# A change to a kernel

A Trainium2 kernel in raw Bass. Each change is traced through the code before it is run; then its result is given, and at the end why.

## The inputs

From the reference program:

~~~python
kernel_name = 'mk_flamingo_gated_d1_seqx_r4_21e41c'
~~~

The reference program's inputs, by name, type and shape:

~~~text
x: float32 [8, 256, 512]
ctx_2048: float32 [8, 256, 512]
g_xattn: float32 [1]
g_ffn: float32 [1]
L0_ffn_norm_w: float32 [512]
L0_ffn_gate_w: float32 [16, 512]
L0_ffn_gate_b: float32 [16]
L0_ffn_w1: float32 [16, 1024, 512]
L0_ffn_b1: float32 [16, 1024]
L0_ffn_w2: float32 [16, 512, 512]
L0_ffn_b2: float32 [16, 512]
~~~

## The kernel

This version passes the check below. Parts that the changes do not touch are left out, as marked.

~~~python
import math
from contextlib import ExitStack
import concourse.bass as bass
from concourse import mybir
ALU = mybir.AluOpType
ACT = mybir.ActivationFunctionType
AX = mybir.AxisListType
F32 = mybir.dt.float32
F32R = mybir.dt.float32r
# ... lines 10 to 15 stand in the diff
SIGMOID_LIMIT = 1.0 / (1.0 + math.exp(-ALPHA * LIMIT))
EPS = 1e-5
DMA = 16
PIECE = 1024
def gated_attention_moe(nc, x, ctx_k, ctx_v, gates_in, norm_w, gate_wt, gate_b, w_cat, b_cat, out):
    T, H = x.shape
    B = ctx_v.shape[0]
    S = T // B
    E = gate_b.shape[0]
    I = H
    J = S // P
    KT = H // P
    WCOLS = w_cat.shape[2]
    W1COLS = KT * 2 * I
# ... lines 30 to 34 left out
    BPE = T // P
    CAP = E * BPE
    MAXB = T * TOPK // P + E + 6
# ... lines 38 to 43 stand in the diff
            return stack.enter_context(nc.sbuf_tensor(name, shape, dt))
        def sem(name):
            return ctx.enter_context(nc.semaphore(name))
        ident = sb("ident", [P, P])
        ident_r = sb("ident_r", [P, P], F32R)
# ... lines 49 to 55 left out
        norm_w_bc = sb("norm_w_bc", [P, H])
        gate_b_bc = sb("gate_b_bc", [P, E])
        gate_wt_sb = sb("gate_wt_sb", [P, KT, E])
        iota_e = sb("iota_e", [P, E])
        iota_i = sb("iota_i", [P, E], I32)
        iota_p = sb("iota_p", [P, 1])
        tok_i = sb("tok_i", [P, PAIRS], I32)
        pad_i = sb("pad_i", [P, 1], I32)
        zeros = sb("zeros", [P, H])
        lists = sb("lists", [P, CAP + 3, 2])
# ... lines 66 to 72 stand in the diff
        raw = sb("raw", [P, WCOLS])
        w_hi = [sb("w_hi_even", [P, WCOLS], F32R), None]
# ... lines 75 to 82 stand in the diff
        up_b = sb("up_b", [P, I])
        up_s = sb("up_s", [P, I])
        up_u = sb("up_u", [P, I])
        raw_words = ExitStack()
        hid_r = sb("hid_r", [P, I], F32R, raw_words)
        raw_words.close()
        hid = sb("hid", [P, I])
        ht_hi = sb("ht_hi", [P, KT, P], F32R)
        ht_lo = sb("ht_lo", [P, KT, P], F32R)
        y_sb = sb("y_sb", [P, H])
        y_out = sb("y_out", [P, H])
        a = ExitStack()
        x_sb = sb("x_sb", [P, 4, J, H], F32, a)
        k_sb = sb("k_sb", [P, J, H], F32, a)
        v_sb = sb("v_sb", [P, KT, S], F32, a)
        q = sb("q", [P, J, H], F32, a)
        score = sb("score", [P, KT, H], F32, a)
        x1 = sb("x1", [P, J, H], F32, a)
        z = sb("z", [P, J, H], F32, a)
        base = sb("base", [P, J, H], F32, a)
        raw_words = ExitStack()
        t_sb_r = sb("t_sb_r", [P, J, H], F32R, raw_words)
        raw_words.close()
        t_sb = sb("t_sb", [P, J, H], F32, a)
        t_t = sb("t_t", [P, J, KT, P], F32, a)
# ... lines 108 to 118 left out
        top_i = sb("top_i", [P, J, 8], U32, a)
# ... lines 120 to 130 left out
        rank_i = sb("rank_i", [P, J, TOPK], I32, a)
        col_i = sb("col_i", [P, J, TOPK], I32, a)
        spread = sb("spread", [P, J, TOPK], F32, a)
        lack = sb("lack", [P, 2], F32, a)
        places = [sb(f"place{i}", [P, J, TOPK], I32, a) for i in range(3)]
        tok_f = sb("tok_f", [P, J, TOPK], F32, a)
        entries = [sb(f"entry{i}", [P, J, TOPK, 2], F32, a) for i in range(3)]
        pads = sb("pads", [P, CAP, 2], F32, a)
        n_i = sb("n_i", [P, E], I32, a)
        n_f = sb("n_f", [P, E], F32, a)
        n_end = sb("n_end", [P, E], F32, a)
        skip = sb("skip", [P, E], F32, a)
# ... lines 143 to 152 stand in the diff
        ps_s, ps_o, ps_t, ps_r = (ps[0], ps[1], ps[7]), ps[2:4], ps[4:6], ps[6]
        ps_a, ps_b, ps_y = ps[0], ps[1], ps[3]
        ps_x, ps_h, ps_g = ps[7], ps[2], ps[5]
# ... lines 156 to 170 left out
        pool_own = sem("pool_own")
        norm_ready, z_ready = sem("norm_ready"), sem("z_ready")
        radicand_ready, root_ready, q_ready = sem("radicand_ready"), sem("root_ready"), sem("q_ready")
        s_mm = [sem(f"s_mm{n}") for n in range(KT)]
        s_sig = [sem(f"s_sig{n}") for n in range(KT)]
# ... lines 176 to 178 left out
        base_out, t_out = sem("base_out"), sem("t_out")
        tt_mm, tt_ready = sem("tt_mm"), sem("tt_ready")
        logit_mm, diff_ready, sig_ready = sem("logit_mm"), sem("diff_ready"), sem("sig_ready")
        logit_read = sem("logit_read")
        chosen_ready, rank_mm, entry_ready = sem("chosen_ready"), sem("rank_mm"), sem("entry_ready")
# ... lines 184 to 195 stand in the diff
        ht_mm, ht_hi_ready, ht_ready = sem("ht_mm"), sem("ht_hi_ready"), sem("ht_ready")
        y_mm, y_ready, yo_ready = sem("y_mm"), sem("y_ready"), sem("yo_ready")
        gate_set, index_set, added = sem("gate_set"), sem("index_set"), sem("added")
# ... lines 199 to 202 left out
        out_v = out[0:T, :].rearrange("(b j p) h -> b p j h", j=J, p=P)
        t_v = t_rows[0:T, :].rearrange("(b j p) h -> b p j h", j=J, p=P)
        def wait_past(eng, s, value):
            if not isinstance(value, int) or value > 0:
                eng.wait_ge(s, value)
        def entries_of(b):
# ... lines 209 to 219 stand in the diff
                    if alone is None or share == 3:
                        with eng.Fori(start, end) as before:
                            block(e, parity, before + 1, before, False, 3)
                    else:
                        block(e, parity, start + 1, start, False, share)
                        more(e, parity, share + 1, start + 1, end)
                if alone is not None and share < 3:
                    with eng.If(end <= start):
# ... lines 228 to 245 stand in the diff
            def load_raw(e, parts):
                for k in parts:
                    c = slice(k * PER_LOAD * PIECE, (k + 1) * PER_LOAD * PIECE)
                    sp.dma_start(raw[:, c], w_cat[bass.ds(e, 1), :, c].squeeze(0)).then_inc(raw_in[k], DMA)
            def load_bias(e, parity):
                sp.dma_start(bias[:, parity, :], b_cat[bass.ds(e, 1), :].squeeze(0).partition_broadcast(P)
# ... lines 252 to 255 left out
            for dst, src in ((gate_in_sb[:], gates_in.partition_broadcast(P)),
# ... lines 257 to 259 left out
                sp.dma_start(dst, src).then_inc(const_in, DMA)
            sp.dma_start(v_sb[:], at(v_v, 0)).then_inc(v_in, DMA)
            def load_x(b):
                sp.wait_ge(x_in, DMA * b)
                sp.dma_start(x_sb[:, bass.ds(b % 4, 1)].squeeze(1), at(x_v, b)).then_inc(x_in, DMA)
            def load_k(b):
                sp.wait_ge(s_mm[KT - 1], b)
# ... lines 267 to 270 left out
            def stores(b):
                sp.wait_ge(t_ready, J * (b + 1))
                sp.dma_start(at(t_v, b), t_sb[:]).then_inc(t_out, DMA)
# ... lines 274 to 279 left out
            sp.dma_start(list_rows.rearrange("(p c) w -> p c w", p=P), pads[:]).then_inc(pads_out, DMA)
            sp.wait_ge(dve_const, 1)
            sp.dma_start(out[T:T + 2 * P, :].rearrange("(i p) h -> p i h", p=P),
                         zeros[:].unsqueeze(1).broadcast_to([P, 2, H])).then_inc(spare_out, DMA)
            load_k(1)
            load_v(1)
            sp.dma_start(t_rows[T - 3 * S:, :].rearrange("(i p) h -> p i h", p=P),
                         zeros[:].unsqueeze(1).broadcast_to([P, 3 * J + 2, H])).then_inc(spare_out, DMA)
# ... lines 288 to 308 left out
            sp.dma_start(first_list[:, 0:2, :],
                         list_rows.rearrange("(p e c) w -> p e c w", p=P, c=BPE)[:, 0:2, 0, :]).then_inc(first_in, DMA)
# ... lines 311 to 313 left out
            sp.dma_start(first_list[:, 2:3, :], list_rows.rearrange("(p c) w -> p c w", p=P)[:, 1:2, :]
                         ).then_inc(first_more, DMA)
            stores(B - 1)
# ... lines 317 to 325 stand in the diff
                    sp.wait_ge(hi_ready, NPW * (e + 1) + (k + 1) * PER_LOAD)
                    sp.wait_ge(lo_ready, NPW * (e + 1) + (k + 1) * PER_LOAD)
                    load_raw(e + 2, [k])
            raw_loads(0)
# ... lines 330 to 340 stand in the diff
        @block_.gpsimd
        def _(pool):
# ... lines 343 to 349 left out
            pool.iota(iota_i[:], pattern=[[BPE, E]], base=0, channel_multiplier=0)
            pool.iota(tok_i[:], pattern=[[P, J], [0, TOPK]], base=0, channel_multiplier=1)
            pool.iota(pad_i[:], pattern=[[0, 1]], base=T, channel_multiplier=1).then_inc(pool_const, 1)
            def scatter_entries(b, out=list_out):
                pool.wait_ge(entry_ready, b + 1)
                pool.sem_inc(pool_gate, 1)
                place, entry = entries_of(b)
                for j in range(J):
                    for k in range(TOPK):
                        pool.indirect_dma_start(
                            out=list_rows, out_offset=bass.IndirectOffsetOnAxis(
                                ap=place[:, j, k:k + 1].bitcast(U32), axis=0),
                            in_=entry[:, j, k, :], in_offset=None).then_inc(out, DMA)
# ... lines 363 to 366 left out
            def column(n):
                return pool.value_load(block_col[0:1, bass.ds(n, 1)], min_val=0, max_val=CAP + 2)
            def gather_early(k, column_of, into, landed):
                pool.tensor_copy(first_idx[:, k:k + 1], column_of).then_inc(pool_own, 1)
                pool.wait_ge(pool_own, k + 1)
                pool.sem_inc(pool_gate, 1)
                pool.indirect_dma_start(
                    out=into[:].bitcast(F32), out_offset=None, in_=t_rows,
# ... lines 375 to 403 stand in the diff
                    in_=y_out[:], in_offset=None, compute_op=ALU.add).then_inc(added, DMA)
            pool.wait_ge(first_in, DMA)
            pool.wait_ge(t_out, DMA * (B - 3))
# ... lines 407 to 414 stand in the diff
            scatter_entries(B - 2, list_late)
            scatter_entries(B - 1, list_late)
            pool.wait_ge(base_out, DMA * B)
            pool.wait_ge(list_in, DMA)
            pool.wait_ge(t_out, DMA * B)
# ... lines 420 to 444 stand in the diff
        def _(act):
            def split_hi(e, parity, k):
                c = slice(k * PIECE, (k + 1) * PIECE)
                act.wait_ge(raw_in[k // PER_LOAD], DMA * (e + 1))
                act.activation(w_hi[parity][:, c], raw[:, c], ACT.Copy).then_inc(hi_ready, 1)
# ... lines 450 to 452 left out
            def x_of(b, j):
                if isinstance(b, int):
                    return x_sb[:, b % 4, j, :]
                return x_sb[:, bass.ds(b % 4, 1), j, :].squeeze(1)
            def q_rows(b):
                act.wait_ge(norm_ready, b + 1)
                wait_past(act, s_mm[KT - 1], b)
                for j in range(J - 1 if isinstance(b, int) and b == 0 else J):
                    ins = act.activation(q[:, j, :], x_of(b, j), ACT.Identity, scale=inverse[:, 0, j:j + 1],
                                         bias=shift[:, 0, j:j + 1])
                ins.then_inc(q_ready, 1)
            def z_rows(b):
                act.wait_ge(norm_ready, b + 3)
                wait_past(act, t_ready, J * b)
                for j in range(J):
                    act.activation(z[:, j, :], x1[:, j, :], ACT.Identity, scale=inverse[:, 1, j:j + 1],
                                   bias=shift[:, 1, j:j + 1]).then_inc(z_ready, 1)
            def base_rows(b):
                wait_past(act, base_out, DMA * b)
                for j in range(J):
                    ins = act.activation(base[:, j, :], x1[:, j, :], ACT.Identity, scale=base_scale[:, j:j + 1],
                                         bias=base_shift[:, j:j + 1])
                ins.then_inc(base_ready, 1)
# ... lines 476 to 482 left out
            def turned_out(b):
                wait_past(act, logit_mm, b)
                for j in range(J):
                    act.wait_ge(tt_mm, J * b + j + 1)
# ... lines 487 to 496 left out
            sigmoids(0, range(KT))
            q_rows(1)
            act.wait_ge(ident_ready, 1)
            act.activation(ident_r[:], ident[:], ACT.Copy).then_inc(ident_r_ready, 1)
            act.wait_ge(pool_const, 3)
            act.activation(upper_r[:], upper[:], ACT.Copy)
            act.wait_ge(dve_const, 1)
            act.activation(ones_r[:], ones[:], ACT.Copy).then_inc(count_const, 1)
            def round_(b, q_row=True, pieces=()):
# ... lines 506 to 508 left out
                sigmoids(b, range(1, KT))
# ... lines 510 to 518 left out
                round_(b)
            round_(B - 3, pieces=range(0, 2))
# ... lines 521 to 529 stand in the diff
                act.activation(ht_hi[:].rearrange("p k t -> p (k t)"), ps_h[:], ACT.Copy).then_inc(ht_hi_ready, 1)
            def split_some(e, parity, share, start, end):
                if share < 3 and not (isinstance(e, int) and e == E - 1):
                    for k in range(share * SHARE + start, share * SHARE + end):
                        split_hi(e + 1, 1 - parity, k)
            def gate_of_rows(g):
                act.wait_ge(a_ready, g + 1)
                act.activation(up_s[:], up_a[:], ACT.Sigmoid, scale=ALPHA).then_inc(sg_ready, 1)
            def block(e, parity, g, before, first, share):
                hidden_turned(before)
                split_some(e, parity, share, 0, SHARE // 2)
# ... lines 541 to 546 stand in the diff
            turned_out(B - 1)
            gate_of_rows(0)
# ... lines 549 to 553 left out
                split_hi(1, 1, k)
            hidden_turned(0)
# ... lines 556 to 568 stand in the diff
                act.wait_ge(y_mm, start)
                split_some(e, parity, share, 0, SHARE)
# ... lines 571 to 577 stand in the diff
            class Own:
                def __init__(self):
# ... lines 580 to 583 left out
            def link(ins, gate=False):
                own.k += 1
                ins.then_inc(vec, 1)
                dve.wait_ge(vec, own.base + own.k)
                if gate:
                    dve.sem_inc(dve_gate, 1)
# ... lines 590 to 592 left out
            def x_of(b, j):
                if isinstance(b, int):
                    return x_sb[:, b % 4, j, :]
                return x_sb[:, bass.ds(b % 4, 1), j, :].squeeze(1)
            def norm_stats(which, src, arrived=None):
                for j in range(J):
                    if arrived:
                        arrived(j)
                    ins = dve.bn_stats(stats[:, which, j, :], src(j))
                link(ins, gate=True)
                for j in range(J):
                    ins = dve.bn_aggr(mv[:, which, j, :], stats[:, which, j, :])
                link(ins)
            def q_stats(b):
                def arrived(j):
                    if isinstance(b, int) and b == 0 and j < J - 1:
# ... lines 609 to 612 left out
            def radicands():
                dve.tensor_scalar(radicand[:, 0, :], mv[:, 0, :, 1], EPS, None, ALU.add)
                link(dve.tensor_scalar(radicand[:, 1, :], mv[:, 1, :, 1], EPS, None, ALU.add))
                dve.scalar_tensor_tensor(out=radicand[:, 2, :], in0=radicand[:, 1, :], scalar=EPS,
                                         in1=mv[:, 1, :, 1], op0=ALU.mult, op1=ALU.add).then_inc(radicand_ready, 1)
            def inverses(r, only_q=False):
                dve.wait_ge(root_ready, r + 1)
                link(dve.reciprocal(inverse[:], root[:]))
                wait_past(dve, q_ready, min(r, B) if isinstance(r, int) else r)
                dve.scalar_tensor_tensor(out=shift[:], in0=mv[:, :, :, 0], scalar=-1.0, in1=inverse[:, 0:2, :],
                                         op0=ALU.mult, op1=ALU.mult).then_inc(norm_ready, 1)
# ... lines 624 to 630 left out
            def attended(b, tiles=range(J)):
                wait_past(dve, base_ready, b)
                for j in tiles:
# ... lines 634 to 636 left out
                    ins = dve.bn_stats(stats[:, 1, j, :], x1[:, j, :])
                if J - 1 not in tiles:
                    return
                dve.sem_inc(x1_ready, 1)
                link(ins, gate=True)
                for j in range(J):
                    ins = dve.bn_aggr(mv[:, 1, j, :], stats[:, 1, j, :])
                link(ins)
            def token_rows(b):
                wait_past(dve, t_out, DMA * b)
                wait_past(dve, tt_mm, J * b)
                for j in range(J):
                    dve.wait_ge(z_ready, J * b + j + 1)
                    dve.scalar_tensor_tensor(out=t_sb[:, j, :], in0=z[:, j, :], scalar=rrms[:, j:j + 1],
                                             in1=norm_w_bc[:], op0=ALU.mult, op1=ALU.mult).then_inc(t_ready, 1)
            def choose(b, floor=None, experts=2):
                dve.wait_ge(logit_mm, b + 1)
# ... lines 654 to 660 left out
                dve.sem_inc(logit_read, 1)
                for j in range(J):
                    ins = dve.max(top[:, j, :], logits[:, j, :])
# ... lines 664 to 666 left out
                for j in range(J):
                    ins = dve.max_index(top_i[:, j, :], top[:, j, :], logits[:, j, :])
# ... lines 669 to 675 left out
            def weigh(b):
# ... lines 677 to 680 left out
                link(dve.tensor_reduce(den[:], ex[:], AX.X, ALU.add))
                link(dve.reciprocal(den[:], den[:]))
                place, entry = entries_of(b)
                if entry is entries[0]:
                    wait_past(dve, list_out, DMA * PAIRS * b)
                dve.scalar_tensor_tensor(out=entry[:, :, :, 1], in0=ex[:], scalar=tanh_g[:, 1:2],
                                         in1=den[:].unsqueeze(2).broadcast_to([P, J, TOPK]),
                                         op0=ALU.mult, op1=ALU.mult)
                dve.tensor_copy(entry[:, :, :, 0], tok_f[:])
            def enter(b):
                dve.wait_ge(rank_mm, b + 1)
                link(dve.tensor_tensor(
                    hot_rank[:], hot[:], ps_r[:, J * E:2 * J * E].rearrange("p (j e) -> p j e", j=J)
                    .unsqueeze(2).broadcast_to([P, J, TOPK, E]), ALU.mult))
                link(dve.tensor_reduce(rank[:], hot_rank[:], AX.X, ALU.add))
                dve.scalar_tensor_tensor(out=spread[:], in0=rank[:], scalar=float(CAP), in1=top_f[:],
                                         op0=ALU.mult, op1=ALU.add)
                link(dve.tensor_copy(rank_i[:], rank[:]))
                link(dve.tensor_scalar(col_i[:], rank_i[:], P.bit_length() - 1, None, ALU.logical_shift_right))
                dve.scalar_tensor_tensor(out=entries_of(b)[0][:], in0=col_i[:], scalar=float(1 - P * CAP),
                                         in1=spread[:], op0=ALU.mult, op1=ALU.add).then_inc(entry_ready, 1)
                dve.tensor_scalar(tok_f[:], tok_f[:], float(S), None, ALU.add)
                for j in range(J):
                    ins = dve.tensor_tensor(carry[:], carry[:].bitcast(F32), chosen[:, j, :].bitcast(F32), ALU.add)
                    if j < J - 1:
                        link(ins)
                ins.then_inc(carry_ready, 1)
            def split_lo(e, parity, k):
                c = slice(k * PIECE, (k + 1) * PIECE)
                dve.wait_ge(hi_ready, NPW * e + k + 1)
                dve.tensor_tensor(w_lo[parity][:, c], raw[:, c], w_hi[parity][:, c].bitcast(F32), ALU.subtract
                                  ).then_inc(lo_ready, 1)
# ... lines 713 to 718 stand in the diff
                two = pads[:].rearrange("p (c two) w -> p c two w", two=2)
# ... lines 720 to 732 stand in the diff
                q_stats(b)
                radicands()
                inverses(b, only_q=True)
                if b == 0:
                    dve.tensor_scalar(q[:, J - 1, :], x_of(0, J - 1), mv[:, 0, J - 1, 0:1], inverse[:, 0, J - 1:J],
                                      ALU.subtract, ALU.mult).then_inc(q_tile_ready, 1)
# ... lines 739 to 742 left out
            link(dve.tensor_scalar(minus_tanh[:], tanh_g[:], -1.0, None, ALU.mult))
# ... lines 744 to 761 left out
            with dve.Fori(3, B - 3) as b:
                own.next_round(dve.snap(b * links + (start - 2 * links)))
                round_(b)
                assert own.k == links, own.k
            own.next_round(start + (B - 5) * links)
            round_(B - 3, pieces=range(0, 2))
# ... lines 768 to 776 stand in the diff
                                  ht_hi[:].rearrange("p k t -> p (k t)").bitcast(F32), ALU.subtract
# ... lines 778 to 792 stand in the diff
                dve.wait_ge(b_mm, g + 1)
                dve.scalar_tensor_tensor(out=up_b[:], in0=ps_b[:], scalar=1.0, in1=bias[:, parity, I:2 * I],
                                         op0=ALU.add, op1=ALU.add).then_inc(b_read, 1)
# ... lines 796 to 798 left out
            def mix_rows(g):
                dve.wait_ge(sg_ready, g + 1)
                link(dve.scalar_tensor_tensor(out=up_u[:], in0=up_s[:], scalar=SIGMOID_LIMIT, in1=up_b[:],
                                              op0=ALU.min, op1=ALU.mult))
                dve.wait_ge(a_ready, g + 1)
                dve.scalar_tensor_tensor(out=hid[:], in0=up_a[:], scalar=LIMIT, in1=up_u[:],
# ... lines 805 to 814 stand in the diff
                mix_rows(g)
                out_rows(before, 1 - parity if first else parity)
# ... lines 817 to 848 left out
            hidden_lo(0)
# ... lines 850 to 859 left out
            hidden_lo(1)
# ... lines 861 to 867 left out
            hidden_lo(2)
            rows_lo(3)
            dve.wait_ge(count_mm, 1)
            link(dve.tensor_scalar(n_f[:], ps_r[:, 0:E], float(P - 1), None, ALU.add))
            link(dve.tensor_copy(n_i[:], n_f[:]))
            link(dve.tensor_scalar(n_i[:], n_i[:], P.bit_length() - 1, None, ALU.logical_shift_right))
            link(dve.tensor_copy(n_f[:], n_i[:]))
# ... lines 875 to 881 stand in the diff
            link(dve.scalar_tensor_tensor(out=passed[:], in0=n_end[:], scalar=iota_p[:, 0:1], in1=n_f[:],
                                          op0=ALU.is_le, op1=ALU.mult))
            link(dve.tensor_reduce(col_p[:], passed[:, 0:E - 1], AX.X, ALU.add))
# ... lines 885 to 890 stand in the diff
            rows_lo(4)
# ... lines 892 to 897 stand in the diff
            hidden_lo(last)
            out_rows(last, (E - 1) % 2)
        @block_.tensor
        def _(pe):
            def scores(b, ns):
                for n in ns:
                    if n == 0:
                        pe.wait_ge(q_ready, b + 1)
                        if isinstance(b, int) and b == 0:
                            pe.wait_ge(q_tile_ready, 1)
                        pe.wait_ge(k_in, DMA * (b + 1))
                    if n == 0:
                        wait_past(pe, s_sig[KT - 1], b)
                    elif n == 3:
                        pe.wait_ge(s_sig[0], b + 1)
                    for j in range(J):
                        ins = pe.matmul(ps_s[n % 3][:], q[:, j, n * P:(n + 1) * P], k_sb[:, j, :],
                                        start=j == 0, stop=j == J - 1)
                    ins.then_inc(s_mm[n], 1)
            def attend(b, j):
# ... lines 918 to 920 left out
                for n in range(KT):
                    pe.wait_ge(s_sig[n], b + 1)
                    ins = pe.matmul(ps_o[j][:], v_sb[:, n, j * P:(j + 1) * P], score[:, n, :],
                                    start=n == 0, stop=n == KT - 1)
                ins.then_inc(o_mm[j], 1)
            def turn_t(b):
                for j in range(J):
                    pe.wait_ge(t_ready, J * b + j + 1)
                    wait_past(pe, tt_ready, J * b)
                    for k in range(KT):
                        ins = pe.transpose(ps_t[j][:, k * P:(k + 1) * P].bitcast(F32R), t_sb_r[:, j, k * P:(k + 1) * P], ident_r[:])
                    ins.then_inc(tt_mm, 1)
            def router(b, total=False):
# ... lines 934 to 937 left out
                for j in range(J):
                    pe.wait_ge(tt_ready, J * b + j + 1)
                    for k in range(KT):
                        ins = pe.matmul(ps_r[:, j * E:(j + 1) * E], t_t[:, j, k, :], gate_wt_sb[:, k, :],
                                        start=k == 0, stop=k == KT - 1)
                ins.then_inc(logit_mm, 1)
            def ranks(b):
                pe.wait_ge(chosen_ready, b + 1)
                pe.wait_ge(carry_ready, b + 1)
                for j in range(J):
# ... lines 948 to 951 left out
                    ins = pe.matmul(o, ones_r[:], carry[:], start=False, stop=True)
                ins.then_inc(rank_mm, 1)
            scores(0, range(KT))
# ... lines 955 to 960 left out
            def round_(b, before=True):
                scores(b, [0])
                if before:
                    ranks(b - 2)
                scores(b, range(1, KT))
# ... lines 966 to 970 left out
            with pe.Fori(2, B - 2) as b:
# ... lines 972 to 993 stand in the diff
                    c = slice(col + k * step, col + k * step + 512)
                    for lhs, rhs in ((hi, wh), (hi, wl), (lo, wh)):
                        ins = pe.matmul(dst[:], lhs[:, k, :], rhs[:, c], start=n == 0, stop=n == 3 * KT - 1)
                        n += 1
# ... lines 998 to 1004 stand in the diff
                wait_past(pe, a_ready, g)
                product(ps_a, xt_hi, xt_lo, w_hi[parity], w_lo[parity], 0, 2 * I).then_inc(a_mm, 1)
            def linear_product(g, parity):
                wait_past(pe, b_read, g)
                product(ps_b, xt_hi, xt_lo, w_hi[parity], w_lo[parity], I, 2 * I).then_inc(b_mm, 1)
            def block(e, parity, g, before, first, share):
                if first:
                    pe.wait_ge(hi_ready, NPW * e + NP1)
                    pe.wait_ge(lo_ready, NPW * e + NP1)
# ... lines 1014 to 1020 stand in the diff
                    pe.wait_ge(lo_ready, NPW * (e + 1))
            def keep_clock_up(count):
                for _ in range(count):
                    pe.matmul(ps_g[:], ident_r[:], w_hi[0][:, 0:512], start=True, stop=True)
            scores(B - 2, [0])
            ranks(B - 4)
            scores(B - 2, range(1, KT))
# ... lines 1028 to 1033 left out
            scores(B - 1, range(1, KT))
# ... lines 1035 to 1037 left out
            turn_rows(0)
# ... lines 1039 to 1047 left out
            turn_rows(1)
# ... lines 1049 to 1068 left out
            turn_rows(3)
# ... lines 1070 to 1077 left out
            turn_rows(4)
            last = over_experts(pe, block)
            keep_clock_up(2)
            turn_hidden(last)
            keep_clock_up(6)
            down(last, (E - 1) % 2)
def kernel(**inputs):
# ... lines 1085 to 1089 left out
    w1 = np.asarray(inputs["L0_ffn_w1"])
    b1 = np.asarray(inputs["L0_ffn_b1"])
# ... lines 1092 to 1098 stand in the diff
        "in_x": x.reshape(B * S, H),
        "in_ctx": c.reshape(B * S, H),
# ... lines 1101 to 1103 left out
        "in_gate_wt": np.asarray(inputs["L0_ffn_gate_w"]).T,
        "in_gate_b": np.asarray(inputs["L0_ffn_gate_b"]),
        "in_w": np.concatenate([w1, w2], axis=2),
        "in_b": np.concatenate([b1, np.asarray(inputs["L0_ffn_b2"])], axis=1),
# ... lines 1108 to 1112 left out
    out = nc.dram_tensor("out_rows", [B * S + 256, H], F32, kind="ExternalOutput").ap()
    gated_attention_moe(nc, *args, out)
    r = run_bass_kernel_spmd(nc, [arrays], core_ids=[0])
    return r.results[0]["out_rows"][:B * S].reshape(B, S, H)
~~~

## The check

Each version is built for the chip and then run in the instruction-level simulator with its race detector on. The run must end, and the outputs must be finite and agree with the reference within bounds. A version can fail by a data race, a semaphore race, a deadlock, NaN or inf, wrong values, a read of memory that it has not written, or a refusal by the build. The simulator fills memory that was never written with NaN and refuses most reads of bytes that still belong to an earlier tile. The race detector takes semaphore waits and drains, with what follows from them, as order. Queue order serves between TensorE's matmuls and transposes, except in the row-tile case below; on another engine it does not order a compute instruction's write after an earlier compute instruction's read, whatever the distance. It also counts as data races, when nothing orders them, two engines on one PSUM bank and 32-partition quadrant, reads included; two matmuls from different row tiles of one tiling mode into one bank and quadrant; and two Pool instructions in which different Q7 cores both read or both write the same 16 partitions, the cores being counted from each operand's start partition. A wait on an engine's compute instruction covers its earlier compute instructions. Most reads of SBUF or PSUM bytes last written under another tensor's name are refused, padding included.

## Change 1, to the kernel above

~~~diff
--- before.py
+++ after.py
@@ -10,6 +10,9 @@
 I32 = mybir.dt.int32
 U32 = mybir.dt.uint32
 P = 128
+BANDS = 4
+BAND = P // BANDS
+EARLY = 3
 TOPK = 4
 LIMIT = 7.0
 ALPHA = 1.702
@@ -38,6 +41,7 @@
     MAXG = MAXB + 5
     PAIRS = J * TOPK
     t_rows = nc.dram_tensor("t_rows", [T + 2 * P, H], F32, kind="Internal").ap()
+    t_bands = t_rows.rearrange("t (b f) -> (t b) f", b=BANDS)
     list_rows = nc.dram_tensor("list_rows", [P * CAP, 2], F32, kind="Internal").ap()
     with ExitStack() as ctx:
         def sb(name, shape, dt=F32, stack=ctx):
@@ -66,7 +70,7 @@
         last_block = sb("last_block", [P, E], I32)
         block_col = sb("block_col", [P, MAXG + 1], I32)
         first_list = sb("first_list", [P, 3, 2])
-        gather_idx = sb("gather_idx", [P, 1], U32)
+        gather_idx = sb("gather_idx", [P, BANDS], U32)
         add_idx = sb("add_idx", [P, 1], U32)
         add_gate = sb("add_gate", [P, 1])
         first_idx = sb("first_idx", [P, 5], U32)
@@ -75,8 +79,12 @@
         w_lo = [sb("w_lo_even", [P, WCOLS], F32R), None]
         bias = sb("bias", [P, 2, 3 * H])
         xg = sb("xg", [P, H], F32R)
-        xg_second = sb("xg_second", [P, H], F32R)
-        xg_third = sb("xg_third", [P, H], F32R)
+        early_rows = ExitStack()
+        xg_second = sb("xg_second", [P, H], F32R, early_rows)
+        xg_third = sb("xg_third", [P, H], F32R, early_rows)
+        early_rows.close()
+        xt_f = sb("xt_f", [P, KT, P])
+        y_last = sb("y_last", [P, H])
         xt_hi = sb("xt_hi", [P, KT, P], F32R)
         xt_lo = sb("xt_lo", [P, KT, P], F32R)
         up_a = sb("up_a", [P, I])
@@ -143,10 +151,12 @@
         least = sb("least", [P, E], F32, a)
         passed = sb("passed", [P, E], F32, a)
         col_p = sb("col_p", [P, 1], F32, a)
+        band_i = sb("band_i", [P, 1], I32, a)
+        band = sb("band", [P, 1], F32, a)
         a.close()
         w_hi[1] = sb("w_hi_odd", [P, WCOLS], F32R)
         w_lo[1] = sb("w_lo_odd", [P, WCOLS], F32R)
-        y_last = sb("y_last", [P, H])
+        band_lists = sb("band_lists", [P, BANDS, CAP + 3, 2])
         last_idx = sb("last_idx", [P, 1], U32)
         last_gate = sb("last_gate", [P, 1])
         ps = [ctx.enter_context(nc.psum_tensor(f"bank{i}", [P, 512], F32)) for i in range(8)]
@@ -184,12 +194,15 @@
         carry_ready = sem("carry_ready")
         list_out, list_late, list_in = sem("list_out"), sem("list_late"), sem("list_in")
         first_in, first_more = sem("first_in"), sem("first_more")
+        bands_in, bands_ready, band_ready = sem("bands_in"), sem("bands_ready"), sem("band_ready")
         count_mm, col_ready, col_mm, table_ready = sem("count_mm"), sem("col_ready"), sem("col_mm"), sem("table_ready")
         pool_gate = sem("pool_gate")
         raw_in = [sem(f"raw_in{k}") for k in range(LOADS)]
         bias_in = sem("bias_in")
         hi_ready, lo_ready = sem("hi_ready"), sem("lo_ready")
         gathered, second_in, third_in = sem("gathered"), sem("second_in"), sem("third_in")
+        rows_in = sem("rows_in_left"), sem("rows_in_right")
+        turned = sem("turned_left"), sem("turned_right")
         xt_mm, xt_hi_ready, xt_ready = sem("xt_mm"), sem("xt_hi_ready"), sem("xt_ready")
         a_mm, b_mm, b_read = sem("a_mm"), sem("b_mm"), sem("b_read")
         a_ready, sg_ready, hid_ready = sem("a_ready"), sem("sg_ready"), sem("hid_ready")
@@ -209,11 +222,13 @@
             own = max(b - (B - 3), 0) if isinstance(b, int) else 0
             return places[own], entries[own]
         def rows_of(g):
-            if not isinstance(g, int):
-                return xg
             return xg_second if g in (1, 4) else xg_third if g == 2 else xg
+        def turned_of(g):
+            return ps_x[:] if isinstance(g, int) else xt_f[:].rearrange("p k t -> p (k t)")
         def at(view, b):
             return view[bass.ds(b, 1)].squeeze(0) if not isinstance(b, int) else view[b]
+        def last_of(eng, e):
+            return eng.snap(eng.value_load(last_block[0:1, e], min_val=0, max_val=MAXB - EARLY) + EARLY)
         def over_experts(eng, block, alone=None):
             def more(e, parity, share, start, end):
                 with eng.If(start < end):
@@ -228,18 +243,17 @@
                         for k in range(share, 3):
                             alone(e, parity, k, start)
             def expert(e, parity):
-                before = eng.value_load(last_block[0:1, bass.ds(e - 1, 1)], min_val=0, max_val=MAXB)
-                end = eng.value_load(last_block[0:1, bass.ds(e, 1)], min_val=0, max_val=MAXB)
+                before = last_of(eng, bass.ds(e - 1, 1))
+                end = last_of(eng, bass.ds(e, 1))
                 block(e, parity, before + 1, before, True, 0)
                 more(e, parity, 1, before + 1, end)
             eng.wait_ge(table_ready, 1)
-            end = eng.value_load(last_block[0:1, 0:1], min_val=3, max_val=MAXB)
-            more(0, 0, 3, 3, end)
+            more(0, 0, 3, EARLY, last_of(eng, slice(0, 1)))
             with eng.Fori(1, E - 1, 2) as e:
                 expert(e, 1)
                 expert(e + 1, 0)
             expert(E - 1, (E - 1) % 2)
-            return eng.value_load(last_block[0:1, E - 1:E], min_val=0, max_val=MAXB)
+            return last_of(eng, slice(E - 1, E))
         block_ = ctx.enter_context(nc.Block())
         @block_.sync
         def _(sp):
@@ -317,9 +331,15 @@
             load_second(range(4, LOADS))
             sp.wait_ge(list_late, DMA * PAIRS * 2)
             sp.dma_start(lists[:, 0:CAP, :], list_rows.rearrange("(p c) w -> p c w", p=P)).then_inc(list_in, DMA)
+            sp.wait_ge(t_out, DMA * B)
+            sp.wait_ge(tt_mm, J * B)
+            sp.wait_ge(logit_mm, B)
+            for b in range(BANDS):
+                sp.dma_start(band_lists[b * BAND:(b + 1) * BAND, :, 0:CAP, :],
+                             list_rows.rearrange("(s p c) w -> p s c w", s=BANDS, p=BAND)).then_inc(bands_in, DMA)
             sp.wait_ge(table_ready, 1)
             def expert_loads(e, parity, last_prev):
-                sp.wait_ge(y_ready, last_prev + 2)
+                sp.wait_ge(y_ready, last_prev + 1)
                 load_bias(e + 1, 1 - parity)
             def raw_loads(e):
                 for k in range(LOADS):
@@ -330,11 +350,11 @@
             with sp.Fori(1, E - 3, 2) as e:
                 for k, parity in ((0, 1), (1, 0)):
                     sp.sem_inc(sp_gate, 1)
-                    before = sp.value_load(last_block[0:1, bass.ds(e + k - 1, 1)], min_val=0, max_val=MAXB)
+                    before = last_of(sp, bass.ds(e + k - 1, 1))
                     expert_loads(e + k, parity, before)
                     raw_loads(e + k)
             for e in range(E - 3, E - 1):
-                before = sp.value_load(last_block[0:1, e - 1:e], min_val=0, max_val=MAXB)
+                before = last_of(sp, slice(e - 1, e))
                 expert_loads(e, e % 2, before)
                 if e + 2 < E:
                     raw_loads(e)
@@ -375,29 +395,35 @@
                     in_offset=bass.IndirectOffsetOnAxis(ap=first_idx[:, k:k + 1], axis=0)).then_inc(landed, DMA)
             def gather(g):
                 c = column(g + 1)
-                pool.wait_ge(gathered, DMA * (g - 3))
-                pool.sem_inc(pool_gate, 1)
-                pool.tensor_copy(gather_idx[:], lists[:, bass.ds(c, 1), 0]).then_inc(pool_own, 1)
-                pool.wait_ge(xt_mm, 4 if isinstance(g, int) and g == 5 else g)
-                pool.wait_ge(pool_own, g + 1)
-                pool.sem_inc(pool_gate, 1)
-                pool.indirect_dma_start(
-                    out=xg[:].bitcast(F32), out_offset=None, in_=t_rows,
-                    in_offset=bass.IndirectOffsetOnAxis(ap=gather_idx[:], axis=0)).then_inc(gathered, DMA)
-            def add_rows(n, listed=None):
-                if listed is None:
-                    listed = lists[:, bass.ds(column(n), 1), :].squeeze(1)
-                wait_past(pool, yo_ready, n)
+                for half in range(2):
+                    if isinstance(g, int):
+                        pool.wait_ge(xt_mm, 4)
+                        pool.wait_ge(gathered, 2 * DMA)
+                    else:
+                        pool.wait_ge(turned[half], g - 5)
+                        pool.wait_ge(rows_in[half], 2 * DMA * (g - 5))
+                    pool.sem_inc(pool_gate, 1)
+                    two = slice(2 * half, 2 * half + 2)
+                    pool.tensor_copy(gather_idx[:, two], band_lists[:, two, bass.ds(c, 1), 0].squeeze(2)
+                                     ).then_inc(pool_own, 1)
+                    pool.wait_ge(pool_own, 2 * g + (half - 4))
+                    pool.sem_inc(pool_gate, 1)
+                    for k in (2 * half, 2 * half + 1):
+                        pool.indirect_dma_start(
+                            out=xg[:, k * P:(k + 1) * P].bitcast(F32), out_offset=None, in_=t_bands,
+                            in_offset=bass.IndirectOffsetOnAxis(ap=gather_idx[:, k:k + 1], axis=0)
+                        ).then_inc(rows_in[half], DMA)
+            def listed_of(n):
+                return lists[:, bass.ds(column(n), 1), :].squeeze(1)
+            def set_gate(n, listed):
+                wait_past(pool, yo_ready, n - 1)
                 pool.tensor_copy(add_gate[:], listed[:, 1:2]).then_inc(gate_set, 1)
-                wait_past(pool, added, DMA * n)
+            def add_rows(n, listed):
+                wait_past(pool, added, DMA * (n - 1))
                 pool.sem_inc(pool_gate, 1)
                 pool.tensor_copy(add_idx[:], listed[:, 0:1]).then_inc(index_set, 1)
-                pool.wait_ge(gate_set, n + 1)
-                pool.wait_ge(y_ready, n + 1)
-                pool.sem_inc(pool_gate, 1)
-                pool.tensor_scalar(y_out[:], y_sb[:], add_gate[:, 0:1], None, ALU.mult).then_inc(yo_ready, 1)
-                pool.wait_ge(index_set, n + 1)
-                pool.wait_ge(yo_ready, n + 1)
+                pool.wait_ge(index_set, n)
+                pool.wait_ge(yo_ready, n)
                 pool.sem_inc(pool_gate, 1)
                 pool.indirect_dma_start(
                     out=out, out_offset=bass.IndirectOffsetOnAxis(ap=add_idx[:], axis=0),
@@ -407,8 +433,8 @@
             pool.wait_ge(spare_out, 2 * DMA)
             gather_early(0, first_list[:, 0:1, 0], xg, gathered)
             gather_early(1, first_list[:, 1:2, 0], xg_third, third_in)
+            set_gate(1, first_list[:, 0, :])
             scatter_entries(B - 3)
-            add_rows(0, lists[:, CAP, :])
             pool.wait_ge(first_more, DMA)
             pool.wait_ge(t_out, DMA * (B - 2))
             gather_early(2, first_list[:, 2:3, 0], xg_second, second_in)
@@ -420,25 +446,32 @@
             pool.wait_ge(xt_mm, 2)
             gather_early(3, lists[:, 2:3, 0], xg, gathered)
             add_rows(1, first_list[:, 0, :])
+            set_gate(2, lists[:, 1, :])
             gather_early(4, lists[:, 3:4, 0], xg_second, second_in)
+            pool.wait_ge(bands_ready, 1)
             pool.wait_ge(table_ready, 1)
             def block(e, parity, g, before, first, share):
-                add_rows(before)
+                listed = listed_of(g)
+                set_gate(g, listed)
                 gather(g + 2)
+                add_rows(g, listed)
             gather(5)
-            add_rows(2)
+            add_rows(2, lists[:, 1, :])
+            set_gate(3, lists[:, BPE, :])
+            add_rows(3, lists[:, BPE, :])
             last = over_experts(pool, block)
-            final = lists[:, bass.ds(column(last + 1), 1), :].squeeze(1)
+            final = listed_of(last + 1)
             pool.tensor_copy(last_gate[:], final[:, 1:2]).then_inc(last_set, 1)
             pool.tensor_copy(last_idx[:], final[:, 0:1]).then_inc(last_set, 1)
-            add_rows(last)
             pool.wait_ge(last_set, 2)
             pool.wait_ge(yl_ready, 1)
             pool.indirect_dma_start(
                 out=out, out_offset=bass.IndirectOffsetOnAxis(ap=last_idx[:], axis=0),
                 in_=y_last[:], in_offset=None, compute_op=ALU.add).then_inc(added, DMA)
-            pool.wait_ge(added, DMA * (last + 2))
-            pool.wait_ge(gathered, DMA * last)
+            pool.wait_ge(added, DMA * (last + 1))
+            for half in range(2):
+                pool.wait_ge(rows_in[half], 2 * DMA * (last - 2))
+            pool.wait_ge(gathered, 2 * DMA)
             pool.wait_ge(second_in, 2 * DMA)
             pool.wait_ge(third_in, DMA)
         @block_.scalar
@@ -521,9 +554,18 @@
             round_(B - 2, pieces=range(2, 4))
             round_(B - 1, False, pieces=range(4, NPW))
             def rows_turned(g):
-                act.wait_ge(xt_mm, g + 1)
+                if isinstance(g, int):
+                    act.wait_ge(xt_mm, g + 1)
+                else:
+                    act.wait_ge(turned[0], g - 4)
+                    act.wait_ge(turned[1], g - 4)
                 wait_past(act, b_mm, g)
-                act.activation(xt_hi[:].rearrange("p k t -> p (k t)"), ps_x[:], ACT.Copy).then_inc(xt_hi_ready, 1)
+                act.activation(xt_hi[:].rearrange("p k t -> p (k t)"), turned_of(g), ACT.Copy).then_inc(xt_hi_ready, 1)
+            def scale_rows(n):
+                act.wait_ge(gate_set, n)
+                wait_past(act, added, DMA * (n - 1))
+                act.wait_ge(y_ready, n)
+                act.activation(y_out[:], y_sb[:], ACT.Copy, scale=add_gate[:, 0:1]).then_inc(yo_ready, 1)
             act.sem_inc(ht_ready, 1)
             def hidden_turned(g):
                 act.wait_ge(ht_mm, g + 1)
@@ -541,6 +583,7 @@
                 gate_of_rows(g)
                 rows_turned(g + 1)
                 split_some(e, parity, share, SHARE // 2, SHARE)
+                scale_rows(g)
             rows_turned(0)
             roots(B + 1)
             z_rows(B - 1)
@@ -556,13 +599,20 @@
             rows_turned(2)
             gate_of_rows(1)
             hidden_turned(1)
+            scale_rows(1)
             gate_of_rows(2)
             for k in range(NP1, NPW):
                 split_hi(1, 1, k)
             hidden_turned(2)
             rows_turned(3)
             gate_of_rows(3)
+            act.wait_ge(bands_in, BANDS * DMA)
+            act.wait_ge(band_ready, 1)
+            act.activation(band_lists[:, :, 0:CAP, 0], band_lists[:, :, 0:CAP, 0], ACT.Identity,
+                           scale=float(BANDS), bias=band[:, 0:1]).then_inc(bands_ready, 1)
+            scale_rows(2)
             rows_turned(4)
+            scale_rows(3)
             def alone(e, parity, share, start):
                 if isinstance(e, int) and e == E - 1:
                     return
@@ -571,7 +621,7 @@
             last = over_experts(act, block, alone)
             hidden_turned(last)
             act.wait_ge(last_set, 1)
-            act.wait_ge(y_ready, last + 2)
+            act.wait_ge(y_ready, last + 1)
             act.activation(y_last[:], y_sb[:], ACT.Copy, scale=last_gate[:, 0:1]).then_inc(yl_ready, 1)
         @block_.vector
         def _(dve):
@@ -713,6 +763,8 @@
             def lists_and_counters():
                 dve.wait_ge(pool_const, 3)
                 dve.tensor_scalar(iota_p[:], pad_i[:], float(-T), None, ALU.add)
+                link(dve.tensor_scalar(band_i[:], pad_i[:], BAND.bit_length() - 1, None, ALU.logical_shift_right))
+                dve.tensor_scalar(band[:], band_i[:], float(-T // BAND), None, ALU.add).then_inc(band_ready, 1)
                 dve.tensor_copy(iota_e[:], iota_i[:])
                 dve.tensor_copy(tok_f[:].rearrange("p j k -> p (j k)"), tok_i[:])
                 link(dve.memset(pads[:], 0.0))
@@ -720,13 +772,10 @@
                 dve.tensor_copy(two[:, :, 0, 0], pad_i[:].broadcast_to([P, CAP // 2]))
                 dve.tensor_scalar(two[:, :, 1, 0], pad_i[:].broadcast_to([P, CAP // 2]), float(P), None, ALU.add
                                   ).then_inc(pads_ready, 1)
-                link(dve.memset(lists[:, CAP:CAP + 3, :], 0.0))
-                link(dve.tensor_copy(lists[:, CAP:CAP + 3, 0], pad_i[:].broadcast_to([P, 3])))
                 for n, col in enumerate((CAP, 0, 1, BPE)):
                     dve.memset(block_col[0:1, n:n + 1], col)
                 for e in range(E):
                     dve.memset(least[:, e:e + 1], {0: 4.0, 1: 2.0, E - 1: 2.0}.get(e, 1.0))
-                dve.memset(y_sb[:], 0.0).then_inc(y_ready, 1)
             link(dve.memset(mv[:], 1.0))
             dve.sem_inc(carry_ready, 1)
             for b in range(2):
@@ -768,9 +817,17 @@
             round_(B - 2, False, pieces=range(2, 4), floor=P)
             def rows_lo(g):
                 dve.wait_ge(xt_hi_ready, g + 1)
-                dve.tensor_tensor(xt_lo[:].rearrange("p k t -> p (k t)"), ps_x[:],
+                dve.tensor_tensor(xt_lo[:].rearrange("p k t -> p (k t)"), turned_of(g),
                                   xt_hi[:].rearrange("p k t -> p (k t)").bitcast(F32), ALU.subtract
                                   ).then_inc(xt_ready, 1)
+            def turn_half(g, half):
+                dve.wait_ge(rows_in[half], 2 * DMA * (g - 4))
+                dve.wait_ge(xt_hi_ready, g)
+                dve.wait_ge(xt_ready, g)
+                two = slice(2 * half, 2 * half + 2)
+                dve.transpose(xt_f[:].rearrange("p k (s t) -> p s k t", s=BANDS)[:, two],
+                              xg[:].bitcast(F32).rearrange("p (s t k) -> p s k t", s=BANDS, k=KT)[:, two]
+                              ).then_inc(turned[half], 1)
             def hidden_lo(g):
                 dve.wait_ge(ht_hi_ready, g + 1)
                 dve.tensor_tensor(ht_lo[:].rearrange("p k t -> p (k t)"), ps_h[:],
@@ -778,15 +835,14 @@
                                   ).then_inc(ht_ready, 1)
             def out_rows(g, parity):
                 dve.wait_ge(y_mm, g + 1)
-                dve.wait_ge(yo_ready, g + 1)
+                wait_past(dve, yo_ready, g)
                 dve.tensor_tensor(y_sb[:], ps_y[:], bias[:, parity, 2 * I:], ALU.add).then_inc(y_ready, 1)
             def split_some(e, parity, share, start, end):
                 if share < 3 and not (isinstance(e, int) and e == E - 1):
                     for k in range(share * SHARE + start, share * SHARE + end):
                         split_lo(e + 1, 1 - parity, k)
             def gate_rows(g, parity):
-                if isinstance(g, int) and g > 0:
-                    dve.wait_ge(hid_ready, g)
+                wait_past(dve, hid_ready, g)
                 dve.wait_ge(a_mm, g + 1)
                 dve.tensor_tensor(up_a[:], ps_a[:], bias[:, parity, 0:I], ALU.add).then_inc(a_ready, 1)
             def linear_rows(g, parity):
@@ -805,10 +861,12 @@
                                          op0=ALU.min, op1=ALU.mult).then_inc(hid_ready, 1)
             def block(e, parity, g, before, first, share):
                 own.next_round(dve.snap(g * links_b + (start_b - 4 * links_b)))
-                hidden_lo(before)
                 if first:
                     dve.wait_ge(bias_in, DMA * (e + 1))
                 gate_rows(g, parity)
+                turn_half(g + 1, 0)
+                hidden_lo(before)
+                turn_half(g + 1, 1)
                 linear_rows(g, parity)
                 rows_lo(g + 1)
                 clip_rows(g)
@@ -875,7 +933,7 @@
             link(dve.tensor_tensor(n_f[:], n_f[:], least[:], ALU.max))
             link(dve.tensor_tensor_scan(n_end[:], ones[:, 0:E], n_f[:], 0.0, ALU.mult, ALU.add))
             link(dve.tensor_scalar(n_end[:, 0:1], n_end[:, 0:1], 1.0, None, ALU.add))
-            link(dve.tensor_scalar(skip[:], n_end[:], -1.0, None, ALU.add))
+            link(dve.tensor_scalar(skip[:], n_end[:], -1.0 - EARLY, None, ALU.add))
             dve.tensor_copy(last_block[:], skip[:])
             link(dve.tensor_scalar(n_f[:], n_f[:], -1.0, float(BPE), ALU.mult, ALU.add))
             link(dve.tensor_scalar(n_f[:, 0:1], n_f[:, 0:1], 1.0, None, ALU.add))
@@ -885,6 +943,7 @@
             dve.scalar_tensor_tensor(out=col_p[:], in0=col_p[:], scalar=-1.0, in1=iota_p[:],
                                      op0=ALU.add, op1=ALU.add).then_inc(col_ready, 1)
             gate_rows(3, 0)
+            dve.memset(band_lists[:, :, CAP:, 0], float(T * BANDS))
             dve.wait_ge(col_mm, 1)
             dve.tensor_copy(block_col[0:1, 4:], ps_g[0:1, 3:MAXG]).then_inc(table_ready, 1)
             linear_rows(3, 0)
@@ -892,6 +951,7 @@
             clip_rows(3)
             mix_rows(3)
             out_rows(2, 1)
+            dve.wait_ge(xt_mm, 5)
             start_b = own.base + own.k
             links_b = 2
             last = over_experts(dve, block, alone)
@@ -972,22 +1032,22 @@
                 round_(b)
             def turn(dst, src):
                 for k in range(KT):
-                    c = slice(k * P, (k + 1) * P)
-                    ins = pe.transpose(dst[:, c], src[:, c], ident_r[:])
+                    ins = pe.transpose(dst[:, k * P:(k + 1) * P], src(k), ident_r[:])
                 return ins
             def turn_rows(g):
-                if isinstance(g, int) and g in (1, 4):
+                if g in (1, 4):
                     pe.wait_ge(second_in, DMA * (1 if g == 1 else 2))
-                elif isinstance(g, int) and g == 2:
+                elif g == 2:
                     pe.wait_ge(third_in, DMA)
                 else:
-                    pe.wait_ge(gathered, DMA * ({0: 1, 3: 2}.get(g, g - 2) if isinstance(g, int) else g - 2))
+                    pe.wait_ge(gathered, DMA * {0: 1, 3: 2}[g])
                 wait_past(pe, xt_ready, g)
-                turn(ps_x[:].bitcast(F32R), rows_of(g)).then_inc(xt_mm, 1)
+                rows = rows_of(g)[:].rearrange("p (f k) -> p k f", k=KT)
+                turn(ps_x[:].bitcast(F32R), lambda k: rows[:, k]).then_inc(xt_mm, 1)
             def turn_hidden(g):
                 pe.wait_ge(hid_ready, g + 1)
                 pe.wait_ge(ht_ready, g + 1)
-                turn(ps_h[:].bitcast(F32R), hid_r).then_inc(ht_mm, 1)
+                turn(ps_h[:].bitcast(F32R), lambda k: hid_r[:, k * P:(k + 1) * P]).then_inc(ht_mm, 1)
             def product(dst, hi, lo, wh, wl, col, step):
                 n = 0
                 for k in range(KT):
@@ -998,7 +1058,7 @@
                 return ins
             def down(g, parity):
                 pe.wait_ge(ht_ready, g + 2)
-                pe.wait_ge(y_ready, g + 1)
+                wait_past(pe, y_ready, g)
                 product(ps_y, ht_hi, ht_lo, w_hi[parity], w_lo[parity], W1COLS, H).then_inc(y_mm, 1)
             def gate_product(g, parity):
                 pe.wait_ge(xt_ready, g + 1)
@@ -1014,7 +1074,6 @@
                 gate_product(g, parity)
                 turn_hidden(before)
                 linear_product(g, parity)
-                turn_rows(g + 1)
                 down(before, 1 - parity if first else parity)
                 if first:
                     pe.wait_ge(hi_ready, NPW * (e + 1))
@@ -1092,7 +1151,7 @@
     w2 = np.asarray(inputs["L0_ffn_w2"])
     B, S, H = x.shape
     E, I2, _ = w1.shape
-    w1 = w1.reshape(E, I2 // 2, 2, H // 128, 128).transpose(0, 4, 3, 2, 1).reshape(E, 128, -1)
+    w1 = w1.reshape(E, I2 // 2, 2, 128, H // 128).transpose(0, 3, 4, 2, 1).reshape(E, 128, -1)
     w2 = w2.reshape(E, H, I2 // 256, 128).transpose(0, 3, 2, 1).reshape(E, 128, -1)
     b1 = b1.reshape(E, I2 // 2, 2).transpose(0, 2, 1).reshape(E, I2)
     arrays = {
~~~

### Trace

1. Hunks in order.
 - Constants `BANDS=4`, `BAND=32`, `EARLY=3`; DRAM view `t_bands`.
 - `gather_idx` gets 4 columns. `xt_f` and `y_last` lie over `xg_second` and `xg_third`.
 - `band_i`, `band` go in arena `a`; `band_lists` follows `w_lo_odd`.
 - New semaphores `bands_in`, `bands_ready`, `band_ready`, `rows_in`, `turned`.
 - `last_of`, `turned_of`; SP loads `band_lists`, and its `y_ready` count drops by one.
 - Pool: four band gathers per block, `set_gate` split from `add_rows`, scaling moved away.
 - ACT: `scale_rows`, index conversion, `rows_turned` from `xt_f`.
 - DVE: `turn_half`, a moved `hidden_lo`, memsets removed, `skip` shifted by 3.
 - PE: strided `turn_rows`, none inside blocks.
 - Host: w1 feature order.

2. Does the layout agree? The DMA gives partition 32b+p' slot s the list entry of position 32s+p'. ACT makes it token*4+b, so `t_bands` yields features 128b..128b+127 in `xg[32b+p', 128s+f]`, with f=4t+k. The Trainium skill (VectorE: DVE Perf Modes) says the DVE transpose works on separate 32×32 blocks. Block (s,k) puts `xg[32b+p', 128s+4t+k]` at `xt_f[32b+t, k, 32s+p']`, which is feature 4(32b+t)+k. Host `reshape(...,128,H//128)` gives feature 4p+k. `turn_rows` uses `"p (f k) -> p k f"`, also 4f+k. All three agree. Operands are SBUF fp32 with partition plus three free dimensions, and 32 divides every run.

3. Is the band value right? `pad_i`=T+p; shifted by 5 it is T/32+p//32, and adding `-T // BAND` leaves 0..3. Padding tokens reach T+255, so the index is at most 4(T+256)-1, the last row of `t_bands`. Columns CAP.. hold 4T, a spare row that is zeroed. In bounds.

4. Who owns the bytes of `band_lists`? With H=512, S=256, KT=4, J=2, the odd weights take 48 KiB. Arena `a` before `t_sb` is 16+4+4+4+8+4+4+4=48 KiB, so `band_lists` starts on `t_sb` and may run into `t_t`. Readers of `t_sb` are the store and the PE transpose; of `t_t`, the router. SP waits `t_out` 16B, `tt_mm` JB and `logit_mm` B. It has also passed `list_late`, which needs the last `entry_ready`. For the DVE memset of the tail, `a_mm` 4 follows `gathered` 32, whose gather Pool issued after `t_out` 16B. Ordered. Tail and body use disjoint columns, and Pool waits both `bands_ready` and `table_ready`, the latter issued by DVE after the memset. `band` is near the end of the arena.

5. `xt_f` over `xg_second`: the first write is `turn_half(5,0)`, after `dve.wait_ge(xt_mm, 5)`, so the PE has read `xg_second` for block 4. `y_last` is written only at the end, whole, by ACT. Nothing is read under an old name.

6. Gather counts. The five early copies bring `pool_own` to 5. `gather(5)` waits 6 and 7; `gather(6)` waits 8 and 9. `gather(5)` overwrites `xg` after `xt_mm` 4. `gather(6)` waits `turned` 1 and `rows_in` 32 per half, so both the earlier transpose read and the index reads are over. `turn_half(5)` waits 32, the full count of two DMAs, and no DMA of the next trip can fill it in advance. At the end gathers 5..last+2 number last-2, matching `2 * DMA * (last - 2)`.

7. Reuse of `xt_f`: `turn_half(g)` waits `xt_hi_ready` g and `xt_ready` g, which cover both readers of the former rows. `rows_turned(g)` waits both `turned` at g-4 and `b_mm` g; `rows_lo` follows `xt_hi_ready`. Closed.

8. Output numbering. `out_rows(0)` is now `y_ready` 1. `scale_rows(1)` waits `gate_set` 1 and `y_ready` 1. Block g scales g-1, with `listed_of(g)` = block_col[g], whose fixed entries 0, 1, BPE stand at 1, 2, 3. `out_rows(g)` waits `yo_ready` g. `y_out` waits `added` 16(n-1); `add_gate` waits `yo_ready` n-1. The last sum is last adds plus one, `DMA*(last+1)`. Consistent, and `lists[:,CAP..]` has no reader left, since real blocks use columns below CAP.

9. Loop bounds: with counts at their minimum, `n_end[0]`=5, stored 1, `last_of`=4, so block 4 runs. Expert 1: `n_end`=6, stored 2, last 5, so block 5. `skip` feeds only `last_block`; `passed` still reads `n_end`.

10. Deadlock at the start? Pool needs `yo_ready` 1 before `gather_early(4)`. ACT runs `scale_rows(1)` after `hidden_turned(1)`, before `gate_of_rows(2)`. It needs `out_rows(0)`; that line is left out, and the block pattern puts it after `mix_rows(1)`, before anything needing `gate_of_rows(2)`. `scale_rows(2)` needs `gate_set` 2, made before `bands_ready` is awaited. `scale_rows(3)` needs `out_rows(2)`, which needs `yo_ready` 2 and `rows_lo(4)`, served by `rows_turned(4)` just before. No cycle in the printed lines.

11. Deadlock in a middle block g? DVE's `turn_half(g+1)` needs Pool's gather from block g-1, issued ahead of `add_rows`. That gather needs `turned` g-4 from DVE block g-1 and `yo_ready` g-2 from ACT block g-2. All waits point backwards. PE's `linear_product(g)` follows `turn_hidden`, whose `hid_ready` g is old. `hidden_lo` still precedes `mix_rows`, so `hid` is safe; `gate_rows` now waits `hid_ready` g itself, which covers ACT's read of `up_a`.

12. `expert_loads` waits `last_prev + 1`, exactly `out_rows(last_prev)`, the last reader of the other bias half. `block` still has two links, since `turn_half` has none.

13. The riskiest new access is `band_lists` over `t_sb` and `t_t`, closed by SP's three waits. What remains is the left-out start sequence and how the builder treats strided F32R and fp32 DVE transposes. The forecast is a pass.

Verdict before the run: it passes the check (chance of passing: 77 in 100).

### Result

The version passed the check.

## Why change 1 passed

A near version failed with a data race:

~~~text
RaceCondition: Single-core race (core 0)
WRITE(up_a) without proper synchronization with prior op READ(up_a) which is DVE instruction #466, but this WRITE is only synchronized with DVE instructions through #465.
Prior Instruction I-3335 : DVE TensorScalarPtr wait:S[a_ready]>=4 out=[dt.float32@hid_set:[[512, 128], [1, 512]]] in=[dt.float32@up_a_set:[[512, 128], [1, 512]], 7, dt.float32@up_u_set:[[512, 128], [1, 512]]] op0=AluOpType.min reverse0=False op1=AluOpType.mult reverse1=False apply_transpose=False is_tensor_scalar_addr=False is_scalar_tensor_tensor=True is_tensor_tensor_scan=False negate_second_output=False  update:S[hid_ready]++1
[cut]
~~~

From that version to this one:

~~~diff
--- before.py
+++ after.py
@@ -843,6 +843,5 @@
                         split_lo(e + 1, 1 - parity, k)
             def gate_rows(g, parity):
-                if isinstance(g, int) and g > 0:
-                    dve.wait_ge(hid_ready, g)
+                wait_past(dve, hid_ready, g)
                 dve.wait_ge(a_mm, g + 1)
                 dve.tensor_tensor(up_a[:], ps_a[:], bias[:, parity, 0:I], ALU.add).then_inc(a_ready, 1)
~~~

The easiest place to break was `up_a` in the looped `block`. The last statement of `mix_rows` reads it, and the next `gate_rows` overwrites it, both on DVE. The check's text gives the rule: off TensorE, queue order does not order a write after an earlier read.

In the earlier kernel `gate_rows` skipped its wait when g was a register. The protection was `hidden_lo(before)`, which came first. Its `ht_hi_ready` wait follows ACT's `ht_mm` wait, and PE's `turn_hidden` had waited `hid_ready`, which the reading instruction increments. This change puts `hidden_lo(before)` after `gate_rows` and `turn_half(g + 1, 0)`, so that chain arrives too late. `wait_past(dve, hid_ready, g)` replaces it for every g above 0.

The near version kept `if isinstance(g, int) and g > 0`. Its message names the READ as the DVE instruction waiting `a_ready` >= 4 and incrementing `hid_ready`, which is `mix_rows(3)`. The write is likely `gate_rows(4)` in the loop. It was synchronised only through #465, while the read is #466. #465 is likely the linked `up_u` write.

On a chip. No chip run of this version is shown, and a pass in the simulator leaves that open.

The trace in hindsight. The forecast was right, but the deciding risk was only half reached. Step 11 quotes the new wait and says it "covers ACT's read of `up_a`". That is true, but ACT's read was already covered, because `mix_rows` waits `sg_ready`. The wait is needed for DVE's own last read in `mix_rows`, which the step does not name, nor does it name the chain through `hidden_lo` that the reorder removed. Step 10 rested on the left-out line of `out_rows(0)`, and step 4 on values for S and J and on an unseen arena tail. The simulator pass settles those doubts, and the builder's handling of the strided transposes, for the check only.

To carry over. When a statement carrying a wait is moved later in a DVE loop body, check which earlier reads of that same engine its wait chain was ordering before the writes that now precede it, including where a guard drops the direct wait for a register index.
